# A change to a kernel

A Trainium2 kernel in Tile for eight cores. Each change is traced through the code before it is run; then its result is given, and at the end why.

## The inputs

From the reference program:

~~~python
kernel_name = 'mk_seq_postln_d1_jaxref_r4_feef26'
_drawn_inputs = setup_float32
def setup_float32(seed: int=0):
    np.random.seed(seed)
    _w = jnp.asarray
    def _L0_attn_setup():
        import jax, jax.numpy as jnp
        import numpy as np
        B, N, C = (8, 1024, 256)
        key = jax.random.key(0)
        k1, k2, k3 = jax.random.split(key, 3)
        x = jax.random.normal(k1, (B, N, C), dtype=jnp.float32)
        w_qkv = jax.random.normal(k2, (3 * C, C), dtype=jnp.float32) * C ** (-0.5)
        w_conv1 = jax.random.normal(k3, (C,), dtype=jnp.float32) * C ** (-0.5)
        return {'x': x, 'w_qkv': w_qkv, 'w_conv1': w_conv1}
    _L0_attn_in = _L0_attn_setup()
    def _L0_ffn_setup():
        import jax, jax.numpy as jnp
        import numpy as np
        D = 256
        H = 192
        E = 8
        K = 2
        NS = 2
        ROUTE_SCALE = 1.0
        def _gated_mlp(x, w1, w2):
            h = x @ w1.T
            y, g = jnp.split(h, 2, axis=-1)
            return y * jax.nn.silu(g) @ w2.T
        key = jax.random.key(0)
        ks = jax.random.split(key, 6)
        s = 0.02
        return {'x': jax.random.normal(ks[0], (2, 256, D), jnp.float32), 'gate_w': jax.random.normal(ks[1], (E, D), jnp.float32) * s, 'W1': jax.random.normal(ks[2], (E, 2 * H, D), jnp.float32) * s, 'W2': jax.random.normal(ks[3], (E, D, H), jnp.float32) * s, 'Ws1': jax.random.normal(ks[4], (2 * NS * H, D), jnp.float32) * s, 'Ws2': jax.random.normal(ks[5], (D, NS * H), jnp.float32) * s}
    _L0_ffn_in = _L0_ffn_setup()
    _d = {'L0_attn_x': _L0_attn_in['x'], 'L0_attn_w_qkv': _L0_attn_in['w_qkv'], 'L0_attn_w_conv1': _L0_attn_in['w_conv1'], 'L0_ffn_gate_w': _L0_ffn_in['gate_w'], 'L0_ffn_W1': _L0_ffn_in['W1'], 'L0_ffn_W2': _L0_ffn_in['W2'], 'L0_ffn_Ws1': _L0_ffn_in['Ws1'], 'L0_ffn_Ws2': _L0_ffn_in['Ws2']}
    _x0 = _d['L0_attn_x']
    _d['L0_attn_x'] = jax.random.normal(jax.random.fold_in(jax.random.key(0), 1), (2, 2048, 256), dtype=_x0.dtype)
    del _x0
    return _d
def setup_float32(seed=0):
    import zlib
    import numpy as np
    out = dict(_drawn_inputs(seed))
    spreads = {}
    factors = {'L0_ffn_gate_w': 8.0,
     'L0_ffn_W1': 8.0,
     'L0_ffn_W2': 8.0,
     'L0_ffn_Ws1': 2.875,
     'L0_ffn_Ws2': 2.794}
    for name, (base, spread) in spreads.items():
        noise = np.random.default_rng([zlib.crc32(name.encode()), seed]).standard_normal(out[name].shape)
        drawn = base * np.exp(spread * noise) if base else spread * noise
        out[name] = jnp.asarray(drawn.astype(out[name].dtype))
    for name, factor in factors.items():
        out[name] = (out[name] * factor).astype(out[name].dtype)
    return out
def setup_inputs():
    return {k: jnp.asarray(v).astype(jnp.bfloat16) for k, v in setup_float32(0).items()}
~~~

## The kernel

This version passes the check below.

~~~python
import ml_dtypes
import numpy as np
import concourse.tile as tile
from concourse import mybir
import concourse.bass as bass
import concourse.bass_isa as bass_isa
F32 = mybir.dt.float32
BF = mybir.dt.bfloat16
AF = mybir.ActivationFunctionType
ALU = mybir.AluOpType
AX = mybir.AxisListType
def input_shard_spec():
    return {
        "L0_attn_x": ("core_a", ("core_b", "hbm"), None),
        "L0_ffn_W1": (("core_a", "core_b"), None, "hbm"),
        "L0_ffn_W2": (("core_a", "core_b"), "hbm", None),
    }
def kernel(tc, ins, outs):
    nc = tc.nc
    x = ins["L0_attn_x"][:, :, :]
    wqkv = ins["L0_attn_w_qkv"][:, :]
    wc1 = ins["L0_attn_w_conv1"][:]
    gw = ins["L0_ffn_gate_w"]
    W1 = ins["L0_ffn_W1"]
    W2 = ins["L0_ffn_W2"]
    Ws1 = ins["L0_ffn_Ws1"][:, :]
    Ws2 = ins["L0_ffn_Ws2"][:, :]
    out = outs[0][:, :, :]
    NB = -1.0e30
    EPS = 1e-5
    tblnp = np.zeros((8, 16, 16), np.float32)
    selbnp = np.zeros((8, 16, 128), ml_dtypes.bfloat16)
    for c in range(8):
        for r in range(16):
            selbnp[c, r, :] = 1.0 if (r // 8) == (c // 4) else 0.0
            tblnp[c, r, 8 + r // 2] = 1.0
            for q in range(8):
                tblnp[c, r, q] = 0.0 if (q // 4) == (c // 4) else NB
    tbl_d = nc.inline_tensor(tblnp, name="own_sel_table")
    selb_d = nc.inline_tensor(selbnp, name="own_selb_table")
    selnp = np.zeros((8, 4, 128), ml_dtypes.bfloat16)
    for p in range(4):
        selnp[2 * p, p, :64] = 1.0
        selnp[2 * p + 1, p, 64:] = 1.0
    selp_d = nc.inline_tensor(selnp, name="own_selp_table")
    id_d = nc.inline_tensor(np.eye(128).astype(ml_dtypes.bfloat16), name="own_ident")
    from contextlib import ExitStack
    es = ExitStack()
    with es:
        cst = es.enter_context(tc.tile_pool(name="cst", bufs=1))
        wk = es.enter_context(tc.tile_pool(name="wk", bufs=4))
        pbig = es.enter_context(tc.tile_pool(name="pbig", bufs=4, space=bass.MemoryType.PSUM))
        pz = es.enter_context(tc.tile_pool(name="pz", bufs=1, space=bass.MemoryType.PSUM))
        psm = es.enter_context(tc.tile_pool(name="psm", bufs=2, space=bass.MemoryType.PSUM))
        x_sb = cst.tile([128, 4, 256], BF, name="x_sb")
        nc.sync.dma_start(out=x_sb[:], in_=x.flatten().rearrange("(p i d) -> p i d", p=128, i=4))
        wq = cst.tile([128, 6, 256], BF, name="wq")
        wqv = wqkv.rearrange("(k p) d -> p k d", p=128)
        nc.scalar.dma_start(out=wq[:, 0:2, :], in_=wqv[:, 0:2, :])
        cw = cst.tile([128, 2], BF, name="cw")
        nc.scalar.dma_start(out=cw[:], in_=wc1.rearrange("(k p) -> p k", p=128))
        ident = cst.tile([128, 128], BF, name="ident")
        nc.sync.dma_start(out=ident[:], in_=id_d[:, :])
        nc.sync.dma_start(out=wq[:, 2:6, :], in_=wqv[:, 2:6, :])
        pid = nc.gpsimd.partition_id()
        tbl = cst.tile([16, 16], F32, name="tbl")
        nc.gpsimd.dma_start(out=tbl[:], in_=tbl_d[:, :, :][bass.ds(pid, 1), :, :].rearrange("o r f -> (o r) f"))
        selb = cst.tile([16, 128], BF, name="selb")
        nc.gpsimd.dma_start(out=selb[:], in_=selb_d[:, :, :][bass.ds(pid, 1), :, :].rearrange("o r f -> (o r) f"))
        w1n = cst.tile([128, 2, 384], BF, name="w1n")
        for e in range(2):
            nc.sync.dma_start(out=w1n[64 * e:64 * e + 64, :, :], in_=W1[e, :, :].rearrange("(s p j) d -> p s (j d)", s=2, p=64))
        w2n = cst.tile([128, 2, 192], BF, name="w2n")
        nc.sync.dma_start(out=w2n[:], in_=W2[:, :, :].rearrange("e p h -> p e h"))
        ws1n = cst.tile([128, 2, 768], BF, name="ws1n")
        nc.sync.dma_start(out=ws1n[:], in_=Ws1.rearrange("(s p j) d -> p s (j d)", s=2, p=128))
        gwn = cst.tile([8, 256], BF, name="gwn")
        nc.sync.dma_start(out=gwn[:], in_=gw[:, :])
        selp = cst.tile([8, 4, 128], BF, name="selp")
        nc.sync.dma_start(out=selp[:], in_=selp_d[:, :, :])
        ws2n = cst.tile([128, 2, 384], BF, name="ws2n")
        nc.sync.dma_start(out=ws2n[:], in_=Ws2.rearrange("(k p) h -> p k h", p=128))
        nc.scalar.preload_act_table_set("natural_log_exp_and_others")
        recv1 = cst.tile([16, 2, 256], BF, name="recv1")
        w1all = cst.tile([128, 8, 768], BF, name="w1all")
        w2all = cst.tile([128, 8, 384], BF, name="w2all")
        recvm = cst.tile([16, 8, 1], F32, name="recvm")
        recva = cst.tile([16, 2, 257], BF, name="recva")
        every = cst.tile([128, 8, 4, 256], BF, name="every")
        cc = es.enter_context(tc.collective(
            replica_groups=[list(range(8))],
            shared_outs=[recv1[:], recvm[:], recva[:], every[:], w1all[:], w2all[:]], sems=10))
        ET = mybir.EngineType
        es.enter_context(tc.manual_schedule(engines={ET.PE, ET.Activation, ET.DVE, ET.Pool}))
        ones = cst.tile([128, 128], BF, name="ones")
        nc.vector.memset(ones[:], 1.0)
        nhalf = cst.tile([128, 1], F32, name="nhalf")
        nc.vector.memset(nhalf[:], -0.5)
        dum = cst.tile([128, 1], F32, name="dum")
        nc.gpsimd.partition_all_reduce(dum[:], nhalf[:], 128, bass_isa.ReduceOp.max)
        def evac(dst, src, eng):
            if eng == "v":
                nc.vector.tensor_copy(dst, src)
            else:
                nc.scalar.copy(dst, src)
        def transposes(dst, blocks, eng):
            n = len(blocks)
            pt = pbig.tile([128, n, 128], BF, name="big")
            for i, b in enumerate(blocks):
                nc.tensor.transpose(pt[:, i, :b.shape[0]], b, ident[:b.shape[0], :b.shape[0]])
            evac(dst, pt[:], eng)
        xT = cst.tile([128, 2, 512], BF, name="xT")
        xc = cst.tile([128, 4, 256], BF, name="xc")
        xcT = cst.tile([128, 2, 512], BF, name="xcT")
        wkT = cst.tile([128, 2, 2, 128], BF, name="wkT")
        wvT = cst.tile([128, 2, 2, 128], BF, name="wvT")
        gwT = cst.tile([128, 2, 8], BF, name="gwT")
        ws1T = cst.tile([128, 2, 768], BF, name="ws1T")
        ws2T = cst.tile([128, 2, 384], BF, name="ws2T")
        w1m = cst.tile([128, 768], BF, name="w1m")
        w2m = cst.tile([128, 384], BF, name="w2m")
        def w1b(p, k, j, s):
            c = (3 * s + j) * 128
            return ws1T[:, k, c:c + 128] if p == 4 else w1all[:, 2 * p + k, c:c + 128]
        def w2b(p, j):
            c = 128 * j
            return ws2T[:, :, c:c + 128] if p == 4 else w2all[:, 2 * p:2 * p + 2, c:c + 128]
        yq = cst.tile([128, 15, 512], BF, name="yq")
        order = [4, 0, 1, 2, 3]
        def u_xT(k, eng):
            transposes(xT[:, k, :].rearrange("p (b c) -> p b c", c=128), [x_sb[:, i, 128 * k:128 * k + 128] for i in range(4)], eng)
        def u_xcT(k, eng):
            transposes(xcT[:, k, :].rearrange("p (b c) -> p b c", c=128), [xc[:, i, 128 * k:128 * k + 128] for i in range(4)], eng)
        def u_wq(dst, off, eng):
            transposes(dst[:].rearrange("p a b c -> p (a b) c"),
                       [wq[:, off + kc, 128 * kd:128 * kd + 128] for kd in range(2) for kc in range(2)], eng)
        def u_ws1(kd, eng):
            transposes(ws1T[:, kd, :].rearrange("p (b q) -> p b q", q=128),
                       [ws1n[:, s, 256 * j + 128 * kd:256 * j + 128 * kd + 128] for s in range(2) for j in range(3)], eng)
        def u_ws2(eng):
            transposes(ws2T[:].rearrange("p k (j d) -> p (k j) d", j=3),
                       [ws2n[:, kd, :].rearrange("p (q j) -> p q j", j=3)[:, :, j] for kd in range(2) for j in range(3)], eng)
        def u_w1(s, eng):
            transposes(w1m[:, 384 * s:384 * s + 384].rearrange("p (b q) -> p b q", q=128),
                       [w1n[:, s, 128 * j:128 * j + 128] for j in range(3)], eng)
        def u_w2(eng):
            transposes(w2m[:].rearrange("p (j d) -> p j d", j=3),
                       [w2n[:].rearrange("p e (q j) -> p e q j", j=3)[:, :, :, j] for j in range(3)], eng)
        def u_y(n, eng):
            p, j = order[n // 3], n % 3
            yp = pbig.tile([128, 512], F32, name="big")
            for k in range(2):
                nc.tensor.matmul(yp[:], lhsT=w1b(p, k, j, 0), rhs=xcT[:, k, :], start=(k == 0), stop=(k == 1))
            evac(yq[:, n, :], yp[:], eng)
        sumg = cst.tile([128, 8], F32, name="sumg")
        nmean = cst.tile([128, 4], F32, name="nmean")
        mv1 = cst.tile([128, 4, 2], F32, name="mv1")
        xg = cst.tile([128, 4, 8], F32, name="xg")
        wvm = cst.tile([128, 2, 2], BF, name="wvm")
        def u_gw():
            gps = pbig.tile([128, 2, 8], BF, name="big")
            for k in range(2):
                nc.tensor.transpose(gps[:, k, :], gwn[:, 128 * k:128 * k + 128], ident[:8, :8])
            nc.vector.tensor_copy(gwT[:], gps[:])
        def u_xg():
            xg_ps = pbig.tile([128, 5, 8], F32, name="big")
            for i in range(4):
                for k in range(2):
                    nc.tensor.matmul(xg_ps[:, i, :], lhsT=xT[:, k, 128 * i:128 * i + 128], rhs=gwT[:, k, :], start=(k == 0), stop=(k == 1))
            for k in range(2):
                nc.tensor.matmul(xg_ps[:, 4, :], lhsT=ones[:], rhs=gwT[:, k, :], start=(k == 0), stop=(k == 1))
            nc.vector.tensor_copy(sumg[:], xg_ps[:, 4, :])
            for i in range(4):
                nc.vector.scalar_tensor_tensor(out=xg[:, i, :], in0=sumg[:], scalar=nmean[:, i:i + 1], in1=xg_ps[:, i, :],
                                               op0=ALU.mult, op1=ALU.add)
        ws = cst.tile([128, 2], F32, name="wvs")
        def u_wv():
            pt = pbig.tile([128, 2, 2, 128], BF, name="big")
            for kd in range(2):
                for kc in range(2):
                    nc.tensor.transpose(pt[:, kd, kc, :], wq[:, 4 + kc, 128 * kd:128 * kd + 128], ident[:])
            for kd in range(2):
                nc.scalar.activation(wvT[:, kd, :, :], pt[:, kd, :, :], AF.Copy, accum_out=ws[:, kd:kd + 1])
        def u_wvm():
            nc.vector.tensor_scalar(wvm[:, :, 0:1], ws[:].unsqueeze(2), 1.0 / 256.0, None, op0=ALU.mult)
            nc.vector.scalar_tensor_tensor(out=wvm[:, :, 1:2], in0=ws[:].unsqueeze(2), scalar=1.0 / 256.0, in1=wvm[:, :, 0:1],
                                           op0=ALU.mult, op1=ALU.subtract)
        units = []
        def add(f, *a):
            units.append((f, a))
        add(u_ws1, 0, "a"); add(u_ws1, 1, "a"); add(u_gw); add(u_ws2, "a")
        add(u_xcT, 0, "a"); add(u_xcT, 1, "a"); add(u_wvm)
        for n in range(15):
            add(u_y, n, "v" if n == 9 else "a")
            if n == 5:
                add(u_xg)
        def fill(n):
            for _ in range(n):
                if units:
                    f, a = units.pop(0)
                    f(*a)
        ub = psm.tile([128, 256], F32, name="sm")
        for k in range(2):
            nc.tensor.matmul(ub[:], lhsT=cw[:, k:k + 1].to_broadcast([128, 128]), rhs=wq[:, k, :], start=(k == 0), stop=(k == 1))
        agent = cst.tile([128, 4], F32, name="agent")
        scr = cst.tile([128, 4, 256], F32, name="scr")
        for i in range(4):
            nc.vector.tensor_tensor_reduce(out=scr[:, i, :], in0=x_sb[:, i, :], in1=ub[:], scale=1.0 / 16.0, scalar=0.0,
                                           op0=ALU.mult, op1=ALU.add, accum_out=agent[:, i:i + 1])
        u_xT(0, "a")
        u_xT(1, "a")
        u_wq(wkT, 2, "a")
        u_w1(0, "a")
        u_w1(1, "a")
        u_w2("a")
        agb = cst.tile([128, 4, 2], BF, name="agb")
        nc.vector.tensor_copy(agb[:, :, 0:1], agent[:].unsqueeze(2))
        nc.vector.tensor_tensor(out=agb[:, :, 1:2], in0=agent[:].unsqueeze(2), in1=agb[:, :, 0:1], op=ALU.subtract)
        scol_ps = psm.tile([128, 2], F32, name="sm")
        for k in range(2):
            for h in range(2):
                for i in range(4):
                    nc.tensor.matmul(scol_ps[:, k:k + 1], lhsT=x_sb[:, i, 128 * k:128 * k + 128], rhs=agb[:, i, h:h + 1],
                                     start=(i == 0 and h == 0), stop=(i == 3 and h == 1))
        st1 = cst.tile([128, 4, 6], F32, name="st1")
        nc.vector.bn_stats(st1[:, 0, :], x_sb[:, 0, :])
        scol = cst.tile([128, 2, 2], BF, name="scol")
        nc.vector.tensor_copy(scol[:, :, 0:1], scol_ps[:].unsqueeze(2))
        nc.vector.tensor_tensor(out=scol[:, :, 1:2], in0=scol_ps[:].unsqueeze(2), in1=scol[:, :, 0:1], op=ALU.subtract)
        nc.vector.bn_stats(st1[:, 1, :], x_sb[:, 1, :])
        klp = psm.tile([2, 256], F32, name="sm")
        for k in range(2):
            nc.tensor.matmul(klp[:], lhsT=scol[:, k, :], rhs=wkT[:, k, :, :].rearrange("p a b -> p (a b)"), start=(k == 0), stop=(k == 1))
        kl_sb = cst.tile([2, 2, 256], BF, name="kl_sb")
        nc.vector.tensor_copy(kl_sb[:, 0, :], klp[:])
        nc.vector.tensor_tensor(out=kl_sb[:, 1, :], in0=klp[:], in1=kl_sb[:, 0, :], op=ALU.subtract)
        inc1 = cc.remote_dma_broadcast_einops(recv1[:], kl_sb[:], remote_sem=cc.sems[0], repeat="R p h f -> S (R p) h f")
        cc.wait_inc(cc.sems[0], inc1, acquire=[recv1[:]])
        for g in range(2):
            sl = slice(384 * g, 384 * g + 384)
            incw = cc.remote_dma_broadcast_einops(w1all[:, :, sl], w1m[:, sl], remote_sem=cc.sems[(7, 9)[g]], repeat="R p f -> S p R f")
            cc.wait_inc(cc.sems[(7, 9)[g]], incw, acquire=[w1all[:, :, sl]])
        incw2 = cc.remote_dma_broadcast_einops(w2all[:], w2m[:], remote_sem=cc.sems[8], repeat="R p f -> S p R f")
        cc.wait_inc(cc.sems[8], incw2, acquire=[w2all[:]])
        for i in range(2, 4):
            nc.vector.bn_stats(st1[:, i, :], x_sb[:, i, :])
        for i in range(4):
            nc.vector.bn_aggr(mv1[:, i, :], st1[:, i, :])
        nc.vector.tensor_scalar(nmean[:].unsqueeze(2), mv1[:, :, 0:1], -1.0, None, op0=ALU.mult)
        vxe = cst.tile([128, 4], F32, name="vxe")
        nc.vector.tensor_scalar(vxe[:].unsqueeze(2), mv1[:, :, 1:2], EPS, None, op0=ALU.add)
        for i in range(4):
            nc.vector.tensor_scalar(xc[:, i, :], x_sb[:, i, :], mv1[:, i, 0:1], None, op0=ALU.subtract)
        u_wv()
        fill(4)
        kl = psm.tile([128, 256], F32, name="sm")
        for h in range(2):
            nc.tensor.matmul(kl[:], lhsT=selb[:], rhs=recv1[:, h, :], start=(h == 0), stop=(h == 1))
        klc = pz.tile([128, 2], F32, name="z0")
        for k in range(2):
            for h in range(2):
                nc.tensor.matmul(klc[:, k:k + 1], lhsT=recv1[:, h, 128 * k:128 * k + 128], rhs=selb[:, 0:1], start=(h == 0), stop=(h == 1))
        nkm = cst.tile([128, 1], F32, name="nkm")
        nc.vector.tensor_reduce(out=nkm[:], in_=kl[:], axis=AX.X, op=ALU.max, negate=True)
        ecol = cst.tile([128, 2], F32, name="ecol")
        nc.scalar.activation(ecol[:], klc[:], AF.Exp, bias=nkm[:], scale=1.0)
        eb = cst.tile([128, 256], F32, name="eb")
        esum = cst.tile([128, 1], F32, name="esum")
        nc.scalar.activation(eb[:], kl[:], AF.Exp, bias=nkm[:], scale=1.0, accum_out=esum[:])
        ecb = cst.tile([128, 2, 2], BF, name="ecb")
        nc.vector.tensor_copy(ecb[:, :, 0:1], ecol[:].unsqueeze(2))
        nc.vector.tensor_tensor(out=ecb[:, :, 1:2], in0=ecol[:].unsqueeze(2), in1=ecb[:, :, 0:1], op=ALU.subtract)
        fill(3)
        kh = [(k, h) for k in range(2) for h in range(2)]
        b_ps = psm.tile([128, 2], F32, name="sm")
        for kd in range(2):
            for n, (k, h) in enumerate(kh):
                nc.tensor.matmul(b_ps[:, kd:kd + 1], lhsT=wq[:, 4 + k, 128 * kd:128 * kd + 128], rhs=ecb[:, k, h:h + 1], start=(n == 0), stop=(n == 3))
        bb = cst.tile([128, 2, 2], BF, name="bb")
        nc.vector.tensor_copy(bb[:, :, 0:1], b_ps[:].unsqueeze(2))
        nc.vector.tensor_tensor(out=bb[:, :, 1:2], in0=b_ps[:].unsqueeze(2), in1=bb[:, :, 0:1], op=ALU.subtract)
        rin = cst.tile([128, 1], F32, name="rin")
        nc.vector.reciprocal(rin[:], esum[:])
        fill(2)
        l_ps = psm.tile([128, 4], F32, name="sm")
        for i in range(4):
            for n, (k, h) in enumerate(kh):
                nc.tensor.matmul(l_ps[:, i:i + 1], lhsT=xT[:, k, 128 * i:128 * i + 128], rhs=bb[:, k, h:h + 1], start=(n == 0), stop=(n == 3))
        lm = cst.tile([128, 1], F32, name="lm")
        nc.vector.tensor_reduce(out=lm[:], in_=l_ps[:], axis=AX.X, op=ALU.max)
        gm = cst.tile([128, 1], F32, name="gm")
        nc.gpsimd.partition_all_reduce(gm[:], lm[:], 128, bass_isa.ReduceOp.max)
        nlm = cst.tile([128, 1], F32, name="nlm")
        nc.vector.tensor_scalar(nlm[:], gm[:], rin[:], -1.0, op0=ALU.mult, op1=ALU.mult)
        pf = cst.tile([128, 4], F32, name="pf")
        nc.scalar.activation(pf[:], l_ps[:], AF.Exp, bias=nlm[:], scale=rin[:])
        pc = cst.tile([128, 4, 2], BF, name="pc")
        nc.vector.tensor_copy(pc[:, :, 0:1], pf[:].unsqueeze(2))
        nc.vector.tensor_tensor(out=pc[:, :, 1:2], in0=pf[:].unsqueeze(2), in1=pc[:, :, 0:1], op=ALU.subtract)
        incm = cc.remote_dma_broadcast_einops(recvm[:], nlm[0:16, :], remote_sem=cc.sems[1], repeat="R p f -> S p R f")
        cc.wait_inc(cc.sems[1], incm, acquire=[recvm[:]])
        fill(4)
        yps = psm.tile([2, 257], F32, name="sm")
        for i in range(4):
            nc.tensor.matmul(yps[:, 0:256], lhsT=pc[:, i, :], rhs=x_sb[:, i, :], start=(i == 0), stop=(i == 3))
        for i in range(4):
            nc.tensor.matmul(yps[:, 256:257], lhsT=pc[:, i, :], rhs=ones[:, 0:1], start=(i == 0), stop=(i == 3))
        avs = cst.tile([2, 2, 257], BF, name="avs")
        nc.vector.tensor_copy(avs[:, 0, :], yps[:])
        nc.vector.tensor_tensor(out=avs[:, 1, :], in0=yps[:], in1=avs[:, 0, :], op=ALU.subtract)
        inca = cc.remote_dma_broadcast_einops(recva[:], avs[:], remote_sem=cc.sems[2], repeat="R p h f -> S (R p) h f")
        cc.wait_inc(cc.sems[2], inca, acquire=[recva[:]])
        fill(3)
        mm = cst.tile([16, 8], F32, name="mm")
        nc.vector.scalar_tensor_tensor(out=mm[:], in0=recvm[:].rearrange("p r o -> p (r o)"), scalar=-1.0, in1=tbl[:, 0:8], op0=ALU.mult, op1=ALU.add)
        nM = cst.tile([16, 1], F32, name="nM")
        nc.vector.tensor_reduce(out=nM[:], in_=mm[:], axis=AX.X, op=ALU.max, negate=True)
        wall = cst.tile([16, 8], F32, name="wall")
        nc.scalar.activation(wall[:], mm[:], AF.Exp, bias=nM[:], scale=1.0)
        wown = cst.tile([16, 1], F32, name="wown")
        scr8 = cst.tile([16, 8], F32, name="scr8")
        nc.vector.tensor_tensor_reduce(out=scr8[:], in0=wall[:], in1=tbl[:, 8:16], scale=1.0, scalar=0.0,
                                       op0=ALU.mult, op1=ALU.add, accum_out=wown[:])
        wob = cst.tile([16, 2], BF, name="wob")
        nc.vector.tensor_copy(wob[:, 0:1], wown[:])
        nc.vector.tensor_tensor(out=wob[:, 1:2], in0=wown[:], in1=wob[:, 0:1], op=ALU.subtract)
        fill(3)
        yc_ps = psm.tile([128, 3], F32, name="sm")
        wr = ((0, 0), (0, 1), (1, 0))
        for n, (a, h) in enumerate(wr):
            nc.tensor.matmul(yc_ps[:, 2:3], lhsT=wob[:, a:a + 1].to_broadcast([16, 128]), rhs=recva[:, h, 256:257], start=(n == 0), stop=(n == 2))
        for k in range(2):
            for n, (a, h) in enumerate(wr):
                nc.tensor.matmul(yc_ps[:, k:k + 1], lhsT=recva[:, h, 128 * k:128 * k + 128], rhs=wob[:, a:a + 1], start=(n == 0), stop=(n == 2))
        rtot = cst.tile([128, 1], F32, name="rtot")
        nc.vector.reciprocal(rtot[:], yc_ps[:, 2:3])
        yb = cst.tile([128, 2, 2], BF, name="yb")
        nc.vector.tensor_scalar(yb[:, :, 0:1], yc_ps[:, 0:2].unsqueeze(2), rtot[:], None, op0=ALU.mult)
        nc.vector.scalar_tensor_tensor(out=yb[:, :, 1:2], in0=yc_ps[:, 0:2].unsqueeze(2), scalar=rtot[:], in1=yb[:, :, 0:1],
                                       op0=ALU.mult, op1=ALU.subtract)
        fill(1)
        ac_ps = psm.tile([128, 4], F32, name="sm")
        av_ps = pz.tile([128, 256], F32, name="z1")
        km = [(k, h, m) for k in range(2) for h, m in ((0, 0), (0, 1), (1, 0))]
        for n, (k, h, m) in enumerate(km):
            nc.tensor.matmul(ac_ps[:, 2:3], lhsT=yb[:, k, h:h + 1].to_broadcast([128, 128]), rhs=wvm[:, k, m:m + 1], start=(n == 0), stop=(n == 5))
        for c in range(2):
            for n, (k, h) in enumerate(kh):
                nc.tensor.matmul(ac_ps[:, c:c + 1], lhsT=wvT[:, k, c, :], rhs=yb[:, k, h:h + 1], start=(n == 0), stop=(n == 3))
        for n, (k, h) in enumerate(kh):
            nc.tensor.matmul(av_ps[:], lhsT=yb[:, k, h:h + 1].to_broadcast([128, 128]),
                             rhs=wvT[:, k, :, :].rearrange("p a b -> p (a b)"), start=(n == 0), stop=(n == 3))
        amean = cst.tile([128, 1], F32, name="amean")
        nc.vector.tensor_copy(amean[:], ac_ps[:, 2:3])
        avcol = cst.tile([128, 2], F32, name="avcol")
        nc.vector.tensor_scalar(avcol[:], ac_ps[:, 0:2], amean[:], None, op0=ALU.subtract)
        avcb = cst.tile([128, 2, 2], BF, name="avcb")
        nc.vector.tensor_copy(avcb[:, :, 0:1], avcol[:].unsqueeze(2))
        nc.vector.tensor_tensor(out=avcb[:, :, 1:2], in0=avcol[:].unsqueeze(2), in1=avcb[:, :, 0:1], op=ALU.subtract)
        sta = cst.tile([128, 6], F32, name="sta")
        nc.vector.bn_stats(sta[:], av_ps[:])
        mva = cst.tile([128, 2], F32, name="mva")
        nc.vector.bn_aggr(mva[:], sta[:])
        avhl = cst.tile([128, 2, 256], BF, name="avhl")
        nc.scalar.copy(avhl[:, 0, :], av_ps[:])
        fill(1)
        q_ps = psm.tile([128, 12], F32, name="sm")
        for i in range(4):
            for n, (k, h) in enumerate(kh):
                nc.tensor.matmul(q_ps[:, i:i + 1], lhsT=xT[:, k, 128 * i:128 * i + 128], rhs=avcb[:, k, h:h + 1], start=(n == 0), stop=(n == 3))
        for n, (k, h) in enumerate(kh):
            nc.tensor.matmul(q_ps[:, 4:12], lhsT=avcb[:, k, h:h + 1].to_broadcast([128, 128]), rhs=gwT[:, k, :], start=(n == 0), stop=(n == 3))
        var = cst.tile([128, 4], F32, name="var")
        nc.vector.scalar_tensor_tensor(out=var[:], in0=q_ps[:, 0:4], scalar=2.0 / 256.0, in1=vxe[:], op0=ALU.mult, op1=ALU.add)
        lnv = cst.tile([128, 4], F32, name="lnv")
        nc.scalar.activation(lnv[:], var[:], AF.Ln, bias=mva[:, 1:2], scale=1.0)
        R = cst.tile([128, 4], F32, name="R")
        nc.scalar.activation(R[:], lnv[:], AF.Exp, scale=-0.5)
        lg = cst.tile([128, 4, 8], F32, name="lg")
        xga = cst.tile([128, 4, 8], F32, name="xga")
        m8 = cst.tile([128, 4, 8], F32, name="m8")
        nc.vector.tensor_tensor(out=xga[:], in0=xg[:], in1=q_ps[:, 4:12].unsqueeze(1).to_broadcast([128, 4, 8]), op=ALU.add)
        nc.vector.tensor_tensor(out=avhl[:, 1, :], in0=av_ps[:], in1=avhl[:, 0, :], op=ALU.subtract)
        cy_ps = psm.tile([128, 15], F32, name="sm")
        def f_cy(n0, n1):
            for n in range(n0, n1):
                p, j = order[n // 3], n % 3
                for m, (k, h) in enumerate(kh):
                    nc.tensor.matmul(cy_ps[:, n:n + 1], lhsT=w1b(p, k, j, 0), rhs=avcb[:, k, h:h + 1], start=(m == 0), stop=(m == 3))
        fill(100)
        f_cy(0, 9)
        dg = cst.tile([128, 4, 128], BF, name="dg")
        for i in range(4):
            if i % 2:
                nc.scalar.activation(dg[:, i, :], ident[:], AF.Copy, scale=R[:, i:i + 1])
            else:
                nc.vector.tensor_scalar(dg[:, i, :], ident[:], R[:, i:i + 1], None, op0=ALU.mult)
        rb_ps = psm.tile([128, 512], F32, name="sm")
        nc.tensor.matmul(rb_ps[:], lhsT=ones[:], rhs=dg[:].rearrange("p i t -> p (i t)"), start=True, stop=True)
        f_cy(9, 15)
        cy = cst.tile([128, 15], F32, name="cy")
        nc.vector.tensor_tensor(out=lg[:], in0=xga[:], in1=R[:].unsqueeze(2).to_broadcast([128, 4, 8]), op=ALU.mult)
        for i in range(4):
            nc.vector.max(out=m8[:, i, :], in_=lg[:, i, :])
        df = cst.tile([128, 4, 8], F32, name="df")
        nc.vector.tensor_tensor(out=df[:], in0=lg[:], in1=m8[:, :, 0:1].to_broadcast([128, 4, 8]), op=ALU.subtract)
        ex = cst.tile([128, 4, 8], F32, name="ex")
        nc.scalar.activation(ex[:], df[:], AF.Exp)
        Wball = cst.tile([128, 5, 512], BF, name="Wball")
        nc.scalar.copy(Wball[:, 0, :], rb_ps[:])
        x1T = cst.tile([128, 2, 512], BF, name="x1T")
        ADDY = (3, 4, 5, 6, 7, 8, 9, 10)
        def x1half(h):
            for k in range(2):
                nc.vector.scalar_tensor_tensor(out=x1T[:, k, 256 * h:256 * h + 256], in0=xcT[:, k, 256 * h:256 * h + 256],
                                               scalar=avcol[:, k:k + 1], in1=rb_ps[:, 256 * h:256 * h + 256], op0=ALU.add, op1=ALU.mult)
        nc.vector.tensor_copy(cy[:], cy_ps[:])
        x1half(0)
        def yadd(*ns):
            for n in ns:
                nc.scalar.activation(yq[:, n, :], yq[:, n, :], AF.Identity, bias=cy[:, n:n + 1], scale=1.0)
        zp = [pz.tile([128, 2, 256], F32, name=f"z{h}") for h in range(2)]
        sw_t = {}
        a_t = {}
        gp_t = {}
        def f_g(h, ns):
            gp = pbig.tile([128, 2, 256], F32, name="big")
            for m, n in enumerate(ns):
                p, j = order[n // 3], n % 3
                for k in range(2):
                    nc.tensor.matmul(gp[:, m, :], lhsT=w1b(p, k, j, 1), rhs=x1T[:, k, 256 * h:256 * h + 256], start=(k == 0), stop=(k == 1))
            s = wk.tile([128, 2, 256], BF, name="s")
            L = len(ns)
            nc.scalar.activation(s[:, :L, :], gp[:, :L, :], AF.Silu)
            gp_t[h, ns] = s
        def f_a(h, ns, eng):
            s = gp_t[h, ns]
            L = len(ns)
            sw = wk.tile([128, 2, 256], BF, name="sw")
            w0, w1 = ns[0] // 3, ns[-1] // 3
            wb = Wball[:, w0:w1 + 1, 256 * h:256 * h + 256]
            if w0 == w1 and L == 2:
                wb = wb.to_broadcast([128, 2, 256])
            e = nc.gpsimd if eng == "p" else nc.vector
            e.tensor_tensor(out=sw[:, :L, :], in0=s[:, :L, :], in1=wb, op=ALU.mult)
            a = wk.tile([128, 2, 256], BF, name="a")
            if all(n in ADDY for n in ns):
                nc.vector.tensor_tensor(out=a[:, :L, :], in0=yq[:, ns[0]:ns[0] + L, 256 * h:256 * h + 256], in1=sw[:, :L, :], op=ALU.mult)
                a_t[h, ns] = a
                return
            for m, n in enumerate(ns):
                nc.vector.scalar_tensor_tensor(out=a[:, m, :], in0=yq[:, n, 256 * h:256 * h + 256], scalar=cy[:, n:n + 1], in1=sw[:, m, :],
                                               op0=ALU.add, op1=ALU.mult)
            a_t[h, ns] = a
        def f_z(h, ns):
            a = a_t[h, ns]
            for m, n in enumerate(ns):
                p, j = order[n // 3], n % 3
                for i in range(2):
                    nc.tensor.matmul(zp[h][:, i, :].rearrange("p (k d) -> p k d", k=2), lhsT=a[:, m, 128 * i:128 * i + 128],
                                     rhs=w2b(p, j),
                                     start=False, stop=(n == 14), skip_group_check=True)
        def f_res(h):
            for i in range(2):
                for m, r in enumerate((x_sb[:, 2 * h + i, :], avhl[:, 0, :], avhl[:, 1, :])):
                    nc.tensor.matmul(zp[h][:, i, :], lhsT=dg[:, 2 * h + i, :], rhs=r, start=(i == 0 and m == 0), stop=False, skip_group_check=True)
        msk = cst.tile([128, 4, 8], F32, name="msk")
        sme = cst.tile([128, 4], F32, name="sme")
        rse = cst.tile([128, 4], F32, name="rse")
        wm = cst.tile([128, 4, 8], F32, name="wm")
        wd = cst.tile([128, 4, 8], BF, name="wd")
        wt = cst.tile([8, 512], BF, name="wt")
        def gate1():
            nc.vector.tensor_reduce(out=sme[:], in_=ex[:], axis=AX.X, op=ALU.add)
            nc.vector.reciprocal(rse[:], sme[:])
            nc.vector.tensor_tensor(out=rse[:], in0=rse[:], in1=R[:], op=ALU.mult)
            nc.vector.tensor_tensor(out=msk[:], in0=lg[:], in1=m8[:, :, 1:2].to_broadcast([128, 4, 8]), op=ALU.is_ge)
            nc.vector.tensor_tensor(out=wm[:], in0=ex[:], in1=msk[:], op=ALU.mult)
            nc.vector.tensor_tensor(out=wd[:], in0=wm[:], in1=rse[:].unsqueeze(2).to_broadcast([128, 4, 8]), op=ALU.mult)
        def gate2():
            wt_ps = psm.tile([8, 512], BF, name="sm")
            for i in range(4):
                nc.tensor.transpose(wt_ps[:, 128 * i:128 * i + 128], wd[:, i, :], ident[:])
            nc.vector.tensor_copy(wt[:], wt_ps[:])
        def gate3(p, eng):
            wb_ps = psm.tile([128, 512], F32, name="sm")
            nc.tensor.matmul(wb_ps[:], lhsT=selp[:, p, :], rhs=wt[:], start=True, stop=True)
            evac(Wball[:, 1 + p, :], wb_ps[:], eng)
        t_st = cst.tile([128, 4, 6], F32, name="st2")
        mv2 = cst.tile([128, 4, 2], F32, name="mv2")
        ve2 = cst.tile([128, 4], F32, name="ve2")
        r2 = cst.tile([128, 4], F32, name="r2")
        nmr = cst.tile([128, 4], F32, name="nmr")
        mine = cst.tile([128, 4, 256], BF, name="mine")
        outv = out.rearrange("b n d -> (b n d)").rearrange("(r p i d) -> p r i d", r=8, p=128, i=4)
        def ln_stats(h):
            for i in (2 * h, 2 * h + 1):
                nc.vector.bn_stats(t_st[:, i, :], zp[h][:, i % 2, :])
            for i in (2 * h, 2 * h + 1):
                nc.vector.bn_aggr(mv2[:, i, :], t_st[:, i, :])
            nc.vector.tensor_scalar(ve2[:, 2 * h:2 * h + 2].unsqueeze(2), mv2[:, 2 * h:2 * h + 2, 1:2], EPS, None, op0=ALU.add)
        def ln_pow(h):
            sl = slice(2 * h, 2 * h + 2)
            nc.gpsimd.tensor_tensor(out=r2[:, sl], in0=ve2[:, sl], in1=nhalf[:].to_broadcast([128, 2]), op=ALU.pow)
        def ln_out(h):
            sl = slice(2 * h, 2 * h + 2)
            if h:
                nc.vector.tensor_scalar(mine[:, 2, :], zp[1][:, 0, :], mv2[:, 2, 0:1], r2[:, 2:3], op0=ALU.subtract, op1=ALU.mult)
            nc.vector.scalar_tensor_tensor(out=nmr[:, sl].unsqueeze(2), in0=mv2[:, sl, 0:1], scalar=-1.0, in1=r2[:, sl].unsqueeze(2), op0=ALU.mult, op1=ALU.mult)
            for i in (2 * h, 2 * h + 1):
                if i != 2:
                    nc.scalar.activation(mine[:, i, :], zp[h][:, i % 2, :], AF.Identity, bias=nmr[:, i:i + 1], scale=r2[:, i:i + 1])
        def ln_send(h):
            for i in (2 * h, 2 * h + 1):
                inc = cc.remote_dma_broadcast_einops(every[:, :, i, :], mine[:, i, :], remote_sem=cc.sems[3 + i], repeat="R p f -> S p R f")
                cc.wait_inc(cc.sems[3 + i], inc, acquire=[every[:, :, i, :]])
                nc.sync.dma_start(out=outv[:, :, i, :], in_=every[:, :, i, :])
        G = [(0, (0, 1)), (0, (2,)), (1, (0, 1)), (1, (2,))]
        for h in range(2):
            for n in range(3, 15, 2):
                G.append((h, (n, n + 1)))
        f_res(0)
        f_g(*G[0])
        gate1()
        x1half(1)
        f_g(*G[1])
        f_a(*G[0], "p")
        f_res(1)
        gate2()
        f_g(*G[2])
        f_a(*G[1], "p")
        gate3(0, "a")
        f_g(*G[3])
        f_z(*G[0])
        gate3(1, "a")
        f_a(*G[2], "p")
        yadd(3, 4)
        f_z(*G[1])
        gate3(2, "a")
        f_g(*G[4])
        f_a(*G[3], "p")
        f_z(*G[2])
        gate3(3, "a")
        yadd(5, 6)
        f_g(*G[5])
        for t in range(3, len(G)):
            if t == 10:
                ln_stats(0)
            if t == 12:
                ln_out(0)
            if 6 <= t + 3 < len(G):
                f_g(*G[t + 3])
            if t == 4:
                yadd(7, 8)
            if t == 5:
                yadd(9, 10)
            if t + 1 < len(G):
                f_a(*G[t + 1], "v" if t % 4 == 2 else "p")
            if t == 11:
                ln_pow(0)
            if t == 13:
                ln_send(0)
            f_z(*G[t])
        ln_stats(1)
        ln_pow(1)
        ln_out(1)
        ln_send(1)
~~~

## The check

Each version is built for the chip and then run in the instruction-level simulator with its race detector on. The run must end, and the outputs must be finite and agree with the reference within bounds. A version can fail by a data race, a semaphore race, a deadlock, NaN or inf, wrong values, a read of memory that it has not written, or a refusal by the build. The simulator fills memory that was never written with NaN and refuses most reads of bytes that still belong to an earlier tile. Tile gives a tile its slot at its first write; tiles of one tag take their slots in the order in which the code first writes them, while other ready work may be reordered; a deadlock over slots is found when the kernel is built.

## Change 1, to the kernel above

~~~diff
--- before.py
+++ after.py
@@ -53,20 +53,15 @@
         pz = es.enter_context(tc.tile_pool(name="pz", bufs=1, space=bass.MemoryType.PSUM))
         psm = es.enter_context(tc.tile_pool(name="psm", bufs=2, space=bass.MemoryType.PSUM))
         x_sb = cst.tile([128, 4, 256], BF, name="x_sb")
-        nc.sync.dma_start(out=x_sb[:], in_=x.flatten().rearrange("(p i d) -> p i d", p=128, i=4))
         wq = cst.tile([128, 6, 256], BF, name="wq")
         wqv = wqkv.rearrange("(k p) d -> p k d", p=128)
-        nc.scalar.dma_start(out=wq[:, 0:2, :], in_=wqv[:, 0:2, :])
+        nc.sync.dma_start(out=wq[:, 0:2, :], in_=wqv[:, 0:2, :])
+        nc.sync.dma_start(out=x_sb[:], in_=x.flatten().rearrange("(p i d) -> p i d", p=128, i=4))
         cw = cst.tile([128, 2], BF, name="cw")
         nc.scalar.dma_start(out=cw[:], in_=wc1.rearrange("(k p) -> p k", p=128))
         ident = cst.tile([128, 128], BF, name="ident")
         nc.sync.dma_start(out=ident[:], in_=id_d[:, :])
         nc.sync.dma_start(out=wq[:, 2:6, :], in_=wqv[:, 2:6, :])
-        pid = nc.gpsimd.partition_id()
-        tbl = cst.tile([16, 16], F32, name="tbl")
-        nc.gpsimd.dma_start(out=tbl[:], in_=tbl_d[:, :, :][bass.ds(pid, 1), :, :].rearrange("o r f -> (o r) f"))
-        selb = cst.tile([16, 128], BF, name="selb")
-        nc.gpsimd.dma_start(out=selb[:], in_=selb_d[:, :, :][bass.ds(pid, 1), :, :].rearrange("o r f -> (o r) f"))
         w1n = cst.tile([128, 2, 384], BF, name="w1n")
         for e in range(2):
             nc.sync.dma_start(out=w1n[64 * e:64 * e + 64, :, :], in_=W1[e, :, :].rearrange("(s p j) d -> p s (j d)", s=2, p=64))
@@ -92,12 +87,20 @@
             shared_outs=[recv1[:], recvm[:], recva[:], every[:], w1all[:], w2all[:]], sems=10))
         ET = mybir.EngineType
         es.enter_context(tc.manual_schedule(engines={ET.PE, ET.Activation, ET.DVE, ET.Pool}))
-        ones = cst.tile([128, 128], BF, name="ones")
+        ones = cst.tile([128, 512], BF, name="ones")
         nc.vector.memset(ones[:], 1.0)
         nhalf = cst.tile([128, 1], F32, name="nhalf")
         nc.vector.memset(nhalf[:], -0.5)
         dum = cst.tile([128, 1], F32, name="dum")
         nc.gpsimd.partition_all_reduce(dum[:], nhalf[:], 128, bass_isa.ReduceOp.max)
+        pid = nc.gpsimd.partition_id()
+        tbl = cst.tile([16, 16], F32, name="tbl")
+        nc.gpsimd.dma_start(out=tbl[:], in_=tbl_d[:, :, :][bass.ds(pid, 1), :, :].rearrange("o r f -> (o r) f"))
+        selb = cst.tile([16, 128], BF, name="selb")
+        nc.gpsimd.dma_start(out=selb[:], in_=selb_d[:, :, :][bass.ds(pid, 1), :, :].rearrange("o r f -> (o r) f"))
+        warm = pz.tile([128, 512], F32, name="z1")
+        for i in range(6):
+            nc.tensor.matmul(warm[:], lhsT=ones[:, 0:128], rhs=ones[:], start=True, stop=True)
         def evac(dst, src, eng):
             if eng == "v":
                 nc.vector.tensor_copy(dst, src)
@@ -168,7 +171,7 @@
                 for k in range(2):
                     nc.tensor.matmul(xg_ps[:, i, :], lhsT=xT[:, k, 128 * i:128 * i + 128], rhs=gwT[:, k, :], start=(k == 0), stop=(k == 1))
             for k in range(2):
-                nc.tensor.matmul(xg_ps[:, 4, :], lhsT=ones[:], rhs=gwT[:, k, :], start=(k == 0), stop=(k == 1))
+                nc.tensor.matmul(xg_ps[:, 4, :], lhsT=ones[:, 0:128], rhs=gwT[:, k, :], start=(k == 0), stop=(k == 1))
             nc.vector.tensor_copy(sumg[:], xg_ps[:, 4, :])
             for i in range(4):
                 nc.vector.scalar_tensor_tensor(out=xg[:, i, :], in0=sumg[:], scalar=nmean[:, i:i + 1], in1=xg_ps[:, i, :],
@@ -188,12 +191,9 @@
         units = []
         def add(f, *a):
             units.append((f, a))
-        add(u_ws1, 0, "a"); add(u_ws1, 1, "a"); add(u_gw); add(u_ws2, "a")
-        add(u_xcT, 0, "a"); add(u_xcT, 1, "a"); add(u_wvm)
+        add(u_ws2, "a")
         for n in range(15):
-            add(u_y, n, "v" if n == 9 else "a")
-            if n == 5:
-                add(u_xg)
+            add(u_y, n, "v" if n in (7, 8) else "a")
         def fill(n):
             for _ in range(n):
                 if units:
@@ -210,9 +210,7 @@
         u_xT(0, "a")
         u_xT(1, "a")
         u_wq(wkT, 2, "a")
-        u_w1(0, "a")
-        u_w1(1, "a")
-        u_w2("a")
+        u_wv()
         agb = cst.tile([128, 4, 2], BF, name="agb")
         nc.vector.tensor_copy(agb[:, :, 0:1], agent[:].unsqueeze(2))
         nc.vector.tensor_tensor(out=agb[:, :, 1:2], in0=agent[:].unsqueeze(2), in1=agb[:, :, 0:1], op=ALU.subtract)
@@ -222,12 +220,14 @@
                 for i in range(4):
                     nc.tensor.matmul(scol_ps[:, k:k + 1], lhsT=x_sb[:, i, 128 * k:128 * k + 128], rhs=agb[:, i, h:h + 1],
                                      start=(i == 0 and h == 0), stop=(i == 3 and h == 1))
+        u_w1(0, "a")
         st1 = cst.tile([128, 4, 6], F32, name="st1")
         nc.vector.bn_stats(st1[:, 0, :], x_sb[:, 0, :])
+        nc.vector.bn_stats(st1[:, 1, :], x_sb[:, 1, :])
         scol = cst.tile([128, 2, 2], BF, name="scol")
         nc.vector.tensor_copy(scol[:, :, 0:1], scol_ps[:].unsqueeze(2))
         nc.vector.tensor_tensor(out=scol[:, :, 1:2], in0=scol_ps[:].unsqueeze(2), in1=scol[:, :, 0:1], op=ALU.subtract)
-        nc.vector.bn_stats(st1[:, 1, :], x_sb[:, 1, :])
+        nc.vector.bn_stats(st1[:, 2, :], x_sb[:, 2, :])
         klp = psm.tile([2, 256], F32, name="sm")
         for k in range(2):
             nc.tensor.matmul(klp[:], lhsT=scol[:, k, :], rhs=wkT[:, k, :, :].rearrange("p a b -> p (a b)"), start=(k == 0), stop=(k == 1))
@@ -242,17 +242,24 @@
             cc.wait_inc(cc.sems[(7, 9)[g]], incw, acquire=[w1all[:, :, sl]])
         incw2 = cc.remote_dma_broadcast_einops(w2all[:], w2m[:], remote_sem=cc.sems[8], repeat="R p f -> S p R f")
         cc.wait_inc(cc.sems[8], incw2, acquire=[w2all[:]])
-        for i in range(2, 4):
-            nc.vector.bn_stats(st1[:, i, :], x_sb[:, i, :])
+        u_w1(1, "a")
+        u_w2("a")
+        nc.vector.bn_stats(st1[:, 3, :], x_sb[:, 3, :])
         for i in range(4):
             nc.vector.bn_aggr(mv1[:, i, :], st1[:, i, :])
         nc.vector.tensor_scalar(nmean[:].unsqueeze(2), mv1[:, :, 0:1], -1.0, None, op0=ALU.mult)
+        u_ws1(0, "a")
+        for i in range(4):
+            if i < 2:
+                nc.vector.tensor_scalar(xc[:, i, :], x_sb[:, i, :], nmean[:, i:i + 1], None, op0=ALU.add)
+            else:
+                nc.scalar.activation(xc[:, i, :], x_sb[:, i, :], AF.Identity, bias=nmean[:, i:i + 1], scale=1.0)
         vxe = cst.tile([128, 4], F32, name="vxe")
         nc.vector.tensor_scalar(vxe[:].unsqueeze(2), mv1[:, :, 1:2], EPS, None, op0=ALU.add)
-        for i in range(4):
-            nc.vector.tensor_scalar(xc[:, i, :], x_sb[:, i, :], mv1[:, i, 0:1], None, op0=ALU.subtract)
-        u_wv()
-        fill(4)
+        u_ws1(1, "a")
+        u_gw()
+        u_xcT(0, "a")
+        u_xcT(1, "a")
         kl = psm.tile([128, 256], F32, name="sm")
         for h in range(2):
             nc.tensor.matmul(kl[:], lhsT=selb[:], rhs=recv1[:, h, :], start=(h == 0), stop=(h == 1))
@@ -270,7 +277,8 @@
         ecb = cst.tile([128, 2, 2], BF, name="ecb")
         nc.vector.tensor_copy(ecb[:, :, 0:1], ecol[:].unsqueeze(2))
         nc.vector.tensor_tensor(out=ecb[:, :, 1:2], in0=ecol[:].unsqueeze(2), in1=ecb[:, :, 0:1], op=ALU.subtract)
-        fill(3)
+        fill(2)
+        u_wvm()
         kh = [(k, h) for k in range(2) for h in range(2)]
         b_ps = psm.tile([128, 2], F32, name="sm")
         for kd in range(2):
@@ -281,7 +289,7 @@
         nc.vector.tensor_tensor(out=bb[:, :, 1:2], in0=b_ps[:].unsqueeze(2), in1=bb[:, :, 0:1], op=ALU.subtract)
         rin = cst.tile([128, 1], F32, name="rin")
         nc.vector.reciprocal(rin[:], esum[:])
-        fill(2)
+        fill(1)
         l_ps = psm.tile([128, 4], F32, name="sm")
         for i in range(4):
             for n, (k, h) in enumerate(kh):
@@ -299,7 +307,7 @@
         nc.vector.tensor_tensor(out=pc[:, :, 1:2], in0=pf[:].unsqueeze(2), in1=pc[:, :, 0:1], op=ALU.subtract)
         incm = cc.remote_dma_broadcast_einops(recvm[:], nlm[0:16, :], remote_sem=cc.sems[1], repeat="R p f -> S p R f")
         cc.wait_inc(cc.sems[1], incm, acquire=[recvm[:]])
-        fill(4)
+        fill(3)
         yps = psm.tile([2, 257], F32, name="sm")
         for i in range(4):
             nc.tensor.matmul(yps[:, 0:256], lhsT=pc[:, i, :], rhs=x_sb[:, i, :], start=(i == 0), stop=(i == 3))
@@ -310,7 +318,7 @@
         nc.vector.tensor_tensor(out=avs[:, 1, :], in0=yps[:], in1=avs[:, 0, :], op=ALU.subtract)
         inca = cc.remote_dma_broadcast_einops(recva[:], avs[:], remote_sem=cc.sems[2], repeat="R p h f -> S (R p) h f")
         cc.wait_inc(cc.sems[2], inca, acquire=[recva[:]])
-        fill(3)
+        fill(2)
         mm = cst.tile([16, 8], F32, name="mm")
         nc.vector.scalar_tensor_tensor(out=mm[:], in0=recvm[:].rearrange("p r o -> p (r o)"), scalar=-1.0, in1=tbl[:, 0:8], op0=ALU.mult, op1=ALU.add)
         nM = cst.tile([16, 1], F32, name="nM")
@@ -324,7 +332,8 @@
         wob = cst.tile([16, 2], BF, name="wob")
         nc.vector.tensor_copy(wob[:, 0:1], wown[:])
         nc.vector.tensor_tensor(out=wob[:, 1:2], in0=wown[:], in1=wob[:, 0:1], op=ALU.subtract)
-        fill(3)
+        fill(2)
+        u_xg()
         yc_ps = psm.tile([128, 3], F32, name="sm")
         wr = ((0, 0), (0, 1), (1, 0))
         for n, (a, h) in enumerate(wr):
@@ -376,18 +385,23 @@
         nc.scalar.activation(lnv[:], var[:], AF.Ln, bias=mva[:, 1:2], scale=1.0)
         R = cst.tile([128, 4], F32, name="R")
         nc.scalar.activation(R[:], lnv[:], AF.Exp, scale=-0.5)
-        lg = cst.tile([128, 4, 8], F32, name="lg")
         xga = cst.tile([128, 4, 8], F32, name="xga")
         m8 = cst.tile([128, 4, 8], F32, name="m8")
+        df = cst.tile([128, 4, 8], F32, name="df")
+        dfr = cst.tile([128, 4, 8], F32, name="dfr")
+        msk = cst.tile([128, 4, 8], F32, name="msk")
         nc.vector.tensor_tensor(out=xga[:], in0=xg[:], in1=q_ps[:, 4:12].unsqueeze(1).to_broadcast([128, 4, 8]), op=ALU.add)
-        nc.vector.tensor_tensor(out=avhl[:, 1, :], in0=av_ps[:], in1=avhl[:, 0, :], op=ALU.subtract)
+        for i in range(4):
+            nc.vector.max(out=m8[:, i, :], in_=xga[:, i, :])
+        nc.vector.tensor_tensor(out=df[:], in0=xga[:], in1=m8[:, :, 0:1].to_broadcast([128, 4, 8]), op=ALU.subtract)
+        nc.vector.tensor_tensor(out=msk[:], in0=xga[:], in1=m8[:, :, 1:2].to_broadcast([128, 4, 8]), op=ALU.is_ge)
         cy_ps = psm.tile([128, 15], F32, name="sm")
         def f_cy(n0, n1):
             for n in range(n0, n1):
                 p, j = order[n // 3], n % 3
                 for m, (k, h) in enumerate(kh):
                     nc.tensor.matmul(cy_ps[:, n:n + 1], lhsT=w1b(p, k, j, 0), rhs=avcb[:, k, h:h + 1], start=(m == 0), stop=(m == 3))
-        fill(100)
+        fill(1)
         f_cy(0, 9)
         dg = cst.tile([128, 4, 128], BF, name="dg")
         for i in range(4):
@@ -396,25 +410,22 @@
             else:
                 nc.vector.tensor_scalar(dg[:, i, :], ident[:], R[:, i:i + 1], None, op0=ALU.mult)
         rb_ps = psm.tile([128, 512], F32, name="sm")
-        nc.tensor.matmul(rb_ps[:], lhsT=ones[:], rhs=dg[:].rearrange("p i t -> p (i t)"), start=True, stop=True)
+        nc.tensor.matmul(rb_ps[:], lhsT=ones[:, 0:128], rhs=dg[:].rearrange("p i t -> p (i t)"), start=True, stop=True)
+        nc.vector.tensor_tensor(out=dfr[:], in0=df[:], in1=R[:].unsqueeze(2).to_broadcast([128, 4, 8]), op=ALU.mult)
+        ex = cst.tile([128, 4, 8], F32, name="ex")
+        nc.scalar.activation(ex[:], dfr[:], AF.Exp)
+        nc.vector.tensor_tensor(out=avhl[:, 1, :], in0=av_ps[:], in1=avhl[:, 0, :], op=ALU.subtract)
+        cy = cst.tile([128, 15], F32, name="cy")
+        fill(100)
         f_cy(9, 15)
-        cy = cst.tile([128, 15], F32, name="cy")
-        nc.vector.tensor_tensor(out=lg[:], in0=xga[:], in1=R[:].unsqueeze(2).to_broadcast([128, 4, 8]), op=ALU.mult)
-        for i in range(4):
-            nc.vector.max(out=m8[:, i, :], in_=lg[:, i, :])
-        df = cst.tile([128, 4, 8], F32, name="df")
-        nc.vector.tensor_tensor(out=df[:], in0=lg[:], in1=m8[:, :, 0:1].to_broadcast([128, 4, 8]), op=ALU.subtract)
-        ex = cst.tile([128, 4, 8], F32, name="ex")
-        nc.scalar.activation(ex[:], df[:], AF.Exp)
         Wball = cst.tile([128, 5, 512], BF, name="Wball")
         nc.scalar.copy(Wball[:, 0, :], rb_ps[:])
         x1T = cst.tile([128, 2, 512], BF, name="x1T")
-        ADDY = (3, 4, 5, 6, 7, 8, 9, 10)
+        ADDY = (7, 8, 9, 10, 11, 12, 13, 14)
         def x1half(h):
             for k in range(2):
                 nc.vector.scalar_tensor_tensor(out=x1T[:, k, 256 * h:256 * h + 256], in0=xcT[:, k, 256 * h:256 * h + 256],
                                                scalar=avcol[:, k:k + 1], in1=rb_ps[:, 256 * h:256 * h + 256], op0=ALU.add, op1=ALU.mult)
-        nc.vector.tensor_copy(cy[:], cy_ps[:])
         x1half(0)
         def yadd(*ns):
             for n in ns:
@@ -464,7 +475,6 @@
             for i in range(2):
                 for m, r in enumerate((x_sb[:, 2 * h + i, :], avhl[:, 0, :], avhl[:, 1, :])):
                     nc.tensor.matmul(zp[h][:, i, :], lhsT=dg[:, 2 * h + i, :], rhs=r, start=(i == 0 and m == 0), stop=False, skip_group_check=True)
-        msk = cst.tile([128, 4, 8], F32, name="msk")
         sme = cst.tile([128, 4], F32, name="sme")
         rse = cst.tile([128, 4], F32, name="rse")
         wm = cst.tile([128, 4, 8], F32, name="wm")
@@ -474,7 +484,6 @@
             nc.vector.tensor_reduce(out=sme[:], in_=ex[:], axis=AX.X, op=ALU.add)
             nc.vector.reciprocal(rse[:], sme[:])
             nc.vector.tensor_tensor(out=rse[:], in0=rse[:], in1=R[:], op=ALU.mult)
-            nc.vector.tensor_tensor(out=msk[:], in0=lg[:], in1=m8[:, :, 1:2].to_broadcast([128, 4, 8]), op=ALU.is_ge)
             nc.vector.tensor_tensor(out=wm[:], in0=ex[:], in1=msk[:], op=ALU.mult)
             nc.vector.tensor_tensor(out=wd[:], in0=wm[:], in1=rse[:].unsqueeze(2).to_broadcast([128, 4, 8]), op=ALU.mult)
         def gate2():
@@ -519,30 +528,29 @@
         for h in range(2):
             for n in range(3, 15, 2):
                 G.append((h, (n, n + 1)))
-        f_res(0)
         f_g(*G[0])
         gate1()
+        f_res(0)
+        f_g(*G[1])
+        nc.vector.tensor_copy(cy[:], cy_ps[:])
+        gate2()
         x1half(1)
-        f_g(*G[1])
         f_a(*G[0], "p")
+        gate3(0, "a")
+        f_g(*G[2])
+        gate3(1, "a")
+        f_a(*G[1], "p")
+        f_g(*G[3])
+        gate3(2, "a")
         f_res(1)
-        gate2()
-        f_g(*G[2])
-        f_a(*G[1], "p")
-        gate3(0, "a")
-        f_g(*G[3])
         f_z(*G[0])
-        gate3(1, "a")
-        f_a(*G[2], "p")
-        yadd(3, 4)
+        f_g(*G[4])
+        gate3(3, "a")
+        f_a(*G[2], "v")
         f_z(*G[1])
-        gate3(2, "a")
-        f_g(*G[4])
-        f_a(*G[3], "p")
+        f_g(*G[5])
+        f_a(*G[3], "v")
         f_z(*G[2])
-        gate3(3, "a")
-        yadd(5, 6)
-        f_g(*G[5])
         for t in range(3, len(G)):
             if t == 10:
                 ln_stats(0)
@@ -550,12 +558,10 @@
                 ln_out(0)
             if 6 <= t + 3 < len(G):
                 f_g(*G[t + 3])
-            if t == 4:
-                yadd(7, 8)
-            if t == 5:
-                yadd(9, 10)
+            if t in (4, 5, 6, 7):
+                yadd(2 * t - 1, 2 * t)
             if t + 1 < len(G):
-                f_a(*G[t + 1], "v" if t % 4 == 2 else "p")
+                f_a(*G[t + 1], "v" if t in (6, 10, 13, 14) else "p")
             if t == 11:
                 ln_pow(0)
             if t == 13:
~~~

### Trace

1. Inventory of the diff, in its order.
 - Load queues: `wq[:, 0:2, :]` moves to sync ahead of `x_sb`; `tbl`/`selb` and `pid` move below `manual_schedule`.
 - `ones` becomes [128, 512]; six `warm` matmuls write a PSUM tile of tag z1; other uses slice `ones[:, 0:128]`.
 - `units` shrinks to `u_ws2` and fifteen `u_y`.
 - `u_w1(0)`, `u_w1(1)`, `u_w2` leave the spot before `agb`; `u_wv()` takes it. `u_w1(0)` goes after the scol matmuls; `u_w1(1)` and `u_w2` go after the weight broadcasts. `bn_stats` calls 1 and 2 each move one spot earlier.
 - `xc` uses `nmean`, half on ScalarE; `u_ws1`, `u_gw`, `u_xcT` are called directly; `fill` counts change; `u_wvm`, `u_xg` move.
 - The gate works on `xga` with `m8`, `df`, `dfr`, `msk`; the `cy` copy moves to after `f_g(*G[1])`.
 - `ADDY` becomes 7 to 14, with `yadd` at t = 4..7; the final sequence is reordered.

2. `warm = pz.tile([128, 512], F32, name="z1")` takes 2048 bytes, one bank, and each matmul has N = 512. `lhsT` and `rhs` are BF from `ones`, filled by `memset` above them. Nobody reads `warm`; the next z1 tile, `av_ps`, is first written much later on the same PE queue, and its first matmul has `start=(n == 0)`. This closes.

3. `tbl` and `selb`: are they written before their first reads? `selb` is first read in the `kl` matmul and `tbl` in `mm`, both after the two `nc.gpsimd.dma_start` lines. Closed by program order plus tracked dependencies.

4. Who writes `w1m` and `w2m` before the broadcasts? The lines after `kl_sb` now run in this order:
 - `inc1 = cc.remote_dma_broadcast_einops(recv1[:], kl_sb[:], ...)`
 - `for g in range(2):` with `w1m[:, sl]` as source
 - `incw2 = cc.remote_dma_broadcast_einops(w2all[:], w2m[:], ...)`
 - `u_w1(1, "a")`
 - `u_w2("a")`
 
 Trip g = 0: `sl` is 0:384. `u_w1(0, "a")`, called after the scol matmuls, evacuates into `w1m[:, 0:384]`. The source is written.
 Trip g = 1: `sl` is 384:768. The only writer is `u_w1(1, "a")`, through `w1m[:, 384 * s:384 * s + 384]` with s = 1, and it comes below. Columns 384 to 767 have no earlier writer.
 Then `incw2` reads all of `w2m`, whose only writer is `u_w2`, also below.

5. Could another line fill those bytes earlier? `w1m` and `w2m` are named only in their `tile()` calls, in `u_w1`, in `u_w2` and in the broadcasts. The old calls before `agb` are deleted in the hunk that adds `u_wv()`, and `units` never held them. No memset touches either tile, so none fills them.

6. Could scheduling move the writes ahead of the reads? Dependencies come from the access history in traced order. With the read traced first, the later evacuation becomes a write after a read, so it must wait for the broadcast and not the reverse. Even a reordering scheduler would keep that edge. ScalarE is also under `manual_schedule`, so its evacuations keep their written place. For `w2m` the read even precedes the first write, which is where a tile receives its slot. Thus the broadcast has no legitimate contents to send on any schedule.

7. What would follow downstream? `w1all[:, :, 384:768]` feeds `w1b(p, k, j, 1)` in `f_g` for experts p < 4, and `w2all` feeds `w2b` in `f_z`. The memory is NaN-filled in the simulator, so a source read that somehow passed would later carry NaN into `w1all` and `w2all`. The source read itself comes first.

8. Remaining places, briefly. `fill` counts: 2, 1, 3, 2, 2, 1, 1, 1 pop thirteen of the sixteen units and `fill(100)` pops the last three; all `yq` slots 0 to 14 are written before `f_a`. `u_y(0)` needs `ws1T` and `xcT`; both are made before the `kl` matmuls. `u_xg` reads `gwT` and `nmean`, both written above it, and `xg` precedes `xga`. `u_wvm` reads `ws` after `u_wv`.

9. `yadd`: t = 4 handles 7, 8; t = 7 handles 13, 14. `f_a` for G[6], ns (7, 8), is traced at t = 5, and for G[9], ns (13, 14), at t = 8, so each addition leads its use by a trip. Blocks 0 to 6 take the `scalar_tensor_tensor` path with `cy`, as `all(n in ADDY ...)` is false for (5, 6). No element gets `cy` twice or misses it.

10. psm slots (two): does `wt_ps` in `gate2` wait for ever while `cy_ps` and `rb_ps` are live? The `cy` copy stands on VectorE before `gate2`, and its inputs, both `f_cy` calls, precede on PE; so one slot frees. The next tile, in `gate3(0)`, needs a slot again: its matmul reads `wt`, so it follows the copy that is the last read of `wt_ps`; the other slot frees too, since `Wball[:, 0, :]` is already copied and `x1half(1)` waits only for work already issued. The wait ends.

11. Gate values: `dfr = df * R` with R positive, so the top-two mask on `xga` matches the one on scaled logits, and `ex` equals the old exponent. `nmean` added equals the mean subtracted. The z1 reuse by `zp[1]` follows `avhl[:, 1, :]`, now issued before `f_res(1)`. These hold.

12. Weighing: the slot and value checks close. The reads of `w1m[:, 384:768]` and `w2m` before any write hold on every schedule, and they come ahead of any NaN in results. The forecast is a failure by reading never-written memory, with the builder refusing a slotless read or NaN noted downstream as the less likely labels.

Verdict before the run: it reads memory that it has not written, or goes out of bounds (chance of passing: 3 in 100).

### Result

The version read memory that it had not written, or went out of bounds.

~~~text
concourse.bass_interp.WorkerFailure: Worker process crashed during simulation: 1 (exit code 1), 4 (exit code 1), 6 (exit code 1)
Worker 1 raised RuntimeError: Attempt to read data for sbuf tensor w1m_170 (id: 35) accessed memory that's uninitialized
(The other workers' errors are in this exception's `raised`, and on stderr.)
~~~

## Trying a fix

Step 4 found this fault: the tensor `w1m_170` in the message is `w1m`, likely read at trip g = 1. The repair must write `w1m[:, 384:768]` before that broadcast and `w2m` before `incw2`, so both unit calls belong above the loop, after the `kl_sb` send.

~~~diff
--- before.py
+++ after.py
@@ -237,4 +237,6 @@
         inc1 = cc.remote_dma_broadcast_einops(recv1[:], kl_sb[:], remote_sem=cc.sems[0], repeat="R p h f -> S (R p) h f")
         cc.wait_inc(cc.sems[0], inc1, acquire=[recv1[:]])
+        u_w1(1, "a")
+        u_w2("a")
         for g in range(2):
             sl = slice(384 * g, 384 * g + 384)
@@ -243,6 +245,4 @@
         incw2 = cc.remote_dma_broadcast_einops(w2all[:], w2m[:], remote_sem=cc.sems[8], repeat="R p f -> S p R f")
         cc.wait_inc(cc.sems[8], incw2, acquire=[w2all[:]])
-        u_w1(1, "a")
-        u_w2("a")
         nc.vector.bn_stats(st1[:, 3, :], x_sb[:, 3, :])
         for i in range(4):
~~~

Both sources now have their writers ahead of the sends, and each send waits for the evacuations as a tracked read after write. The PE and ScalarE order of the two units is unchanged, so the four `big` slots rotate as before, and no PSUM tile is added. The main risk is a fault in the later gate order or slots that the first one hid; the `sm`, `s` and `a` rotations recounted from the code close, so a pass is likely. Chance of passing: 88 in 100.

The patched version passed the check.

The run confirms that with both writers above the sends nothing reads unwritten memory and the outputs agree; the patched version was not run on a chip. The patch cures the fault and gives up only the place below the sends. `u_w2("a")` could also stand just above `incw2`. No run tested either moved call alone, so the `w2m` half rests on the code.

## Why change 1 failed

The check refuses this read of memory never written, and Tile orders conflicting accesses as the code writes them. In the starting kernel all three unit calls stood ahead of `agb`, above every send; the change left two of them below the sends that read their output. A chip would be harmed too (not run): by the code each core would push whatever bytes lay there into every peer's `w1all` and `w2all`, which feed the matmuls.

The trace in hindsight. The forecast was right. Step 4 decided it, and steps 5 and 6 closed the ways out, an earlier writer and reordering. The recount of step 8 holds: 2 + 1 + 3 + 2 + 2 + 1 + 1 + 1 = 13 of 16 units, leaving 3. The result settles step 12's doubts: the build accepted the sends and the simulator refused the source read before any NaN was reported. Two slips decided nothing. Step 1 says that the other uses of `ones` slice `ones[:, 0:128]`, but the second group of `yps` matmuls still reads `ones[:, 0:1]`. Step 7 calls p < 4 experts, but each such p is a pair of experts, as `selp` maps p to rows 2p and 2p + 1.

To carry over. When a change moves the work that fills a tile past an instruction which reads that tile, a send included, list for each slice read its writer and confirm that it stands above the read; Tile takes its dependencies from the written order, so a writer placed below only waits for the read.
